# A change to a kernel

A Trainium2 kernel in raw Bass. Each change is traced through the code before it is run; then its result is given, and at the end why.

## The inputs

The reference program's inputs, by name, type and shape:

~~~text
x: float32 [6250, 256]
src: int32 [200000]
dst: int32 [200000]
edge_attr_16: float32 [200000, 16]
L0_gnn_W_l: float32 [256, 256]
L0_gnn_b_l: float32 [256]
L0_gnn_W_r: float32 [256, 256]
L0_gnn_b_r: float32 [256]
L0_gnn_W_e: float32 [16, 256]
L0_gnn_att: float32 [4, 64]
L0_gnn_W_res: float32 [256, 256]
L0_gnn_bias: float32 [256]
L0_ffn_W_gat: float32 [256, 16]
L0_ffn_att_src: float32 [4, 4]
L0_ffn_att_dst: float32 [4, 4]
L0_ffn_b_gat: float32 [16]
L0_ffn_ln_gamma: float32 [16]
L0_ffn_ln_beta: float32 [16]
L0_ffn_W1: float32 [4, 256, 512]
L0_ffn_b1: float32 [4, 512]
L0_ffn_W2: float32 [4, 512, 256]
L0_ffn_b2: float32 [4, 256]
L0_ffn_edge_index: int32 [2, 131072]
~~~

## The kernel

This version passes the check below. Parts that the changes do not touch are left out, as marked.

~~~python
import numpy as np
from contextlib import ExitStack
import concourse.bass as bass
from concourse import mybir
F32 = mybir.dt.float32
BF16 = mybir.dt.bfloat16
I32 = mybir.dt.int32
ALU = mybir.AluOpType
ACT = mybir.ActivationFunctionType
AX = mybir.AxisListType
P = 128
N = 6250
NW = 50
NP = NW * P
D = 256
H = 4
C = D // H
# ... lines 18 to 27 left out
G = 4
BE = G * P
NB = -(-EG // BE)
PPS = 7
HPS = PPS * G // 2
S = PPS * G
# ... lines 34 to 43 left out
RW = D + 2 * H + ED + 1
# ... lines 45 to 79 left out
def front(nc, x_d, w_cat, b_cat, att_d, ident_in, g_dst, g_low_d, ea_flat, stack_d, src_in, dst_in, loops_in, sign_in,
          list_d, xlx_d, res_d, xr):
    with Stage(nc, "front") as s:
# ... lines 83 to 91 left out
        cols = [s.sb(f"cols{k}", [P, 2, HC2]) for k in range(2)]
# ... lines 93 to 95 left out
        ident = s.sb("ident", [P, P])
# ... lines 97 to 136 left out
        def wait(eng, sem, value):
            if value > 0:
                eng.wait_ge(sem, value)
# ... lines 140 to 147 left out
        def _(v):
            tt, ts, stt = nc.vector.tensor_tensor, nc.vector.tensor_scalar, nc.vector.scalar_tensor_tensor
# ... lines 150 to 174 left out
            def x_rest(i):
# ... lines 176 to 179 left out
                tt(xr(pair(i), 2), xd[:, :, :], high(xd[:, :, :]), ALU.subtract).then_inc(x_thirds, 1)
# ... lines 181 to 201 left out
            def across(source, j, flip):
# ... lines 203 to 205 left out
                v.sem_inc(rows_ready, 1)
                visit(EARLY + 2 * n)
                for h in range(2):
                    v.wait_ge(lifted, 2 * n + h + 1)
                    d = 1 << (j - 1)
                    to = 0
                    if flip:
# ... lines 213 to 215 left out
                        yt = cols[to][:, h, :].rearrange("c (n u t d) -> c n u t d", u=turns, t=2, d=d)
                        for u in range(turns):
# ... lines 218 to 220 left out
                            stt(yt[:, :, u, 0, :], other, -1.0, kept, ALU.mult, ALU.min)
                            last = stt(yt[:, :, u, 1, :], other, -1.0, kept, ALU.mult, ALU.max)
                        step(v, last)
                    else:
                        exchange(pairs(cols[to][:, h, :], d), pairs(pS[h], d)[0],
                                 upper[h][:, :].rearrange("c (n d) -> c n d", d=d))
                    d //= 2
                    while d:
                        exchange(pairs(cols[1 - to][:, h, :], d), *pairs(cols[to][:, h, :], d))
                        to, d = 1 - to, d // 2
                    v.sem_inc(cols_ready, 1)
                finals.append(to)
# ... lines 233 to 280 left out
            v.sem_inc(merged, 1)
            at = across(last, 7, False)
            step(v, nc.vector.tensor_copy(loops[:, :].bitcast(F32), rows[at][:, :]))
            v.sem_inc(merged, 1)
            x_rest(STEPS - 1)
        @block.tensor
        def _(pe):
            def turn(i):
                pe.wait_ge(normed, i + 1)
                wait(pe, copied, i)
                for u in range(2):
                    for c in range(2):
                        last = nc.tensor.transpose(pT[:, (2 * u + c) * P:(2 * u + c + 1) * P],
                                                   y[:, i % 2, u, c * P:(c + 1) * P], ident[:, :])
# ... lines 295 to 304 left out
            def forth(n, h):
                for k in range(K7 // 2):
                    at = h * HC2 + k * P
                    last = nc.tensor.transpose(pS[h][:, k * P:(k + 1) * P], phases[n][:, at:at + P], ident[:, :])
                last.then_inc(crossed, 1)
            def back(n, h):
                pe.wait_ge(cols_ready, 2 * n + h + 1)
                for k in range(K7 // 2):
                    last = nc.tensor.transpose(pS[h][:, k * P:(k + 1) * P], cols[finals[n]][:, h, k * P:(k + 1) * P],
                                               ident[:, :])
# ... lines 315 to 335 left out
        def _(act):
# ... lines 337 to 360 left out
            def x_top(i):
                act.wait_ge(evicted, 2 * i + 2)
                nc.scalar.copy(xr(pair(i), 0), high(o[:, i % 2, :, 0:D])).then_inc(x_tops, 1)
            def x_second(i):
                if i >= 0:
                    act.wait_ge(x_lefts, i + 1)
                    nc.scalar.copy(xr(pair(i), 1), high(xd[:, :, :])).then_inc(x_seconds, 1)
# ... lines 368 to 394 left out
        def _(sp):
# ... lines 396 to 409 left out
            sp.dma_start(ident[:, :], ident_in).then_inc(ident_here, 16)
# ... lines 411 to 436 left out
            for k, half in enumerate((dst, loops)):
                sp.wait_ge(merged, k + 1)
                sp.dma_start(list_d[0:1, k * ET:(k + 1) * ET].rearrange("o (p n) -> (o p) n", p=P), half[:, :])\
# ... lines 440 to 448 left out
def pair_list(nc, last_d, blk_d, key_d, kval_in, ident_in, rel, ids_d, marks_d, first_d, tail_d, aux_d):
    with Stage(nc, "pairs") as s:
# ... lines 451 to 462 left out
        ident = s.sb("ident", [P, P])
# ... lines 464 to 547 left out
        def _(pool):
# ... lines 549 to 551 left out
            for k in range(KB):
                pool.indirect_dma_start(
                    out=dst[:, k, :], out_offset=None, in_=blk_d,
                    in_offset=bass.IndirectOffsetOnAxis(ap=bi[:, k:k + 1], axis=0)).then_inc(found, 16)
        @block.tensor
        def _(pe):
            pe.wait_ge(dve, marks["own"])
            pe.wait_ge(consts, 48)
            for k in range(KB):
                for g in range(G):
                    last = nc.tensor.transpose(pt[k][:, g, :], kept[:, k, g, :], ident[:, :])
                last.then_inc(turned, 1)
        @block.sync
        def _(sp):
            sp.dma_start(ident[:, :], ident_in).then_inc(consts, 16)
# ... lines 567 to 609 left out
def edges_fused(nc, xr, rel, ids_d, low_d, stack_d, rec_d, marks_d, aux_d, w_e, att_bc, split_in, odd_in, part_in, iota_in,
                ident_in, xlx_d, acc_d):
    with Stage(nc, "gnn") as s:
        ticks_sp, ticks_pool, ticks_pe = s.sem("ticks_sp"), s.sem("ticks_pool"), s.sem("ticks_pe")
        row = s.sb("row", [P, 2 * S, RW])
# ... lines 615 to 642 left out
        ident = s.sb("ident", [P, P])
        part = s.sb("part", [P, 1])
        pick = s.sb("pick", [P, 3])
        pz = [s.ps(f"pz{k}", [P, 512]) for k in range(4)]
        pa = [s.ps(f"pa{k}", [P, 512]) for k in range(2)]
        pl = s.ps("pl", [P, 512])
        pc = s.ps("pc", [P, 512])
        R = S * H
        turned_at, row_at, col_at, fac_at, back_at, top_at = 0, P, 2 * P - 2, 2 * P, 3 * P - R, 4 * P - R
        consts, setup, spread = s.sem("consts"), s.sem("setup"), s.sem("spread")
        low_here, stk_here, rec_here, hotted, agged, hots, eaed, weighed, curred, flushed = (
            s.sems(n, PPS) for n in ("low_here", "stk_here", "rec_here", "hotted", "agged", "hots", "eaed", "weighed",
                                     "curred", "flushed"))
        gathered = s.sems("gathered", HPS)
        multiplied, zadded, scaled, reduced = (s.sems(n, PPS) for n in ("multiplied", "zadded", "scaled", "reduced"))
        masked, lined, assembled, logits_turned = (
            s.sem(n) for n in ("masked", "lined", "assembled", "logits_turned"))
        lin_first = s.sem("lin_first")
        run, run_turned, kept_end, carry_rowed, carried, carry_turned, filled = (
            s.sem(n) for n in ("run", "run_turned", "kept_end", "carry_rowed", "carried", "carry_turned", "filled"))
        back, back_turned, headed, joined, join_turned, topped, gapped, marked = (
            s.sem(n) for n in ("back", "back_turned", "headed", "joined", "join_turned", "topped", "gapped", "marked"))
        exped, mark_turned, p_in, m_in = (s.sem(n) for n in ("exped", "mark_turned", "p_in", "m_in"))
        apart, faced, fac_here, scale_here, rescaled = (
            s.sem(n) for n in ("apart", "faced", "fac_here", "scale_here", "rescaled"))
        block = s.block()
        marks = {}
        LAST = NSB - 1
        def earlier(sems, j, d, b):
            n = len(sems)
            if j >= d:
                return sems[j - d], b + 1
            return sems[j - d + n], b
        def half(sems, q, b):
            if q < 0:
                q, b = q + HPS, b - 1
            return sems[q % PPS], b * 2 + (q // PPS + 1)
        def wait(eng, sem, value):
            if not (isinstance(value, int) and value <= 0):
                eng.wait_ge(sem, value)
        def slot(par, j):
            return (PPS * par + j) % 2
        def values(eng, kind, at):
            return nc.values_load_multi_w_load_instructions(
# ... lines 687 to 692 stand in the diff
            n = PPS * par + j
            ago = next(d for d in range(1, 2 * PPS) if PLACES[(n - d) % (2 * PPS)] == PLACES[n])
            return half(multiplied, 2 * (j - ago) + 1, b)
        def span(at, n):
            return slice(at, at + n) if isinstance(at, int) else bass.ds(at, n)
        odd = row[0:1, 8:10, :].rearrange("o a n -> o (a n)")[:, 0:NK]
        ident_row, keep_row = row[0:1, 1, 0:P], cur[0:1, :, :].rearrange("o a n -> o (a n)")
        def over(ap):
            return ap.rearrange("o (s h) -> o s h", h=H)
        @block.vector
        def _(v):
            tt, ts = nc.vector.tensor_tensor, nc.vector.tensor_scalar
            stt, scan = nc.vector.scalar_tensor_tensor, nc.vector.tensor_tensor_scan
            step = Chain(setup)
            v.wait_ge(consts, 15 * 16)
            step(v, nc.vector.memset(row[0:1, 1, 0:P], 1.0))
            step(v, nc.vector.memset(keep_row[:, 0:1], 0.0))
            step(v, tt(keep_row[:, 1:NK], ids[:, 1, 1:NK], ids[:, 1, 0:NK - 1], ALU.is_equal))
            marks["kept"] = step.n
            step(v, ts(row[0:1, 2:4, :].rearrange("o a n -> o (a n)")[:, 0:NK], ids[:, 1, 0:NK], -1.0, float(NW),
                       ALU.mult, ALU.add))
            dest = row[0:1, 2:4, :].rearrange("o a n -> o (a n)")
            step(v, tt(dest[:, 0:NK], dest[:, 0:NK], odd, ALU.add))
            step(v, tt(dest[:, 0:NK - 1], dest[:, 0:NK - 1], keep_row[:, 1:NK], ALU.mult))
            step(v, nc.vector.memset(dest[:, NK - 1:NK], 0.0))
            step(v, tt(ids[:, 2, 0:NK], dest[:, 0:NK], ids[:, 1, 0:NK], ALU.add))
            wf, wt = row[:, 0, 0:WL], row[:, 4, 0:WL]
            linear_columns(nc, v, step, wf, att[:, :], z[:, 0, 0:D])
            step(v, ts(att[:, :], att[:, :], 1.0 - SLOPE, None, ALU.mult))
            parts = [row[:, 5 + k, 0:WL] for k in range(3)]
            for k in range(3):
                step(v, nc.vector.tensor_copy(we[:, :], wf))
                step(v, nc.vector.tensor_copy(parts[k], we[:, :]))
                if k < 2:
                    step(v, tt(wf, wf, parts[k], ALU.subtract))
            step(v, ts(wt, parts[0], pick[:, 0:1], None, ALU.mult))
            step(v, stt(wt, parts[1], pick[:, 1:2], wt, ALU.mult, ALU.add))
            step(v, stt(we[:, :], parts[2], pick[:, 2:3], wt, ALU.mult, ALU.add))
            v.wait_ge(spread, 1)
            step(v, nc.vector.tensor_copy(keep[:, :], pz[0][:, 0:NK]))
            step(v, nc.vector.memset(row[:, :, RW - 1:RW], 1.0))
            step(v, nc.vector.memset(cur[:, :, :], 0.0))
            step(v, nc.vector.memset(resc[:, :], 0.0))
            step(v, nc.vector.memset(ends[:, :, :], -BIG))
            step(v, nc.vector.memset(heads[:, :], -BIG))
            step(v, nc.vector.memset(fac[:, 0, :], 0.0))
            step(v, nc.vector.memset(fac[:, 1, :], -1.0))
            marks["ready"] = step.n
            def low_hot(b, par, j):
                g = place(par, j)
                v.wait_ge(low_here[j], (b + 1) * 16)
                wait(v, *freed_by(par, j, b))
                ts(hot_t[:, g, :], low[:, j, :], part[:, 0:1], None, ALU.is_equal).then_inc(hotted[j], 1)
            def halves(ap):
                return ap.rearrange("p (t n) -> p t n", t=2)
            def add(b, par, q):
                v.wait_ge(gathered[q], (b + 1) * 32)
                wait(v, *half(multiplied, q, b))
                wait(v, *half(reduced, q - 2, b))
# ... lines 752 to 760 stand in the diff
                nc.vector.tensor_reduce(lg[:, par, 2 * H * q:2 * H * (q + 1)],
                                        z[:, q % 2, :].rearrange("p (h c) -> p h c", c=C), AX.X, ALU.add)\
                    .then_inc(reduced[q % PPS], 1)
            def linear_part(b, par):
                tt(lin[:, :].rearrange("p (s h) -> p s h", h=H), pl[:, 0:R].rearrange("p (s h) -> p s h", h=H),
                   row[:, S * par:S * par + S, D:WL], ALU.add).then_inc(lined, 1)
            def assemble(c, par):
                wait(v, *half(reduced, HPS - 1, c))
                v.wait_ge(lined, c + 1)
                tt(lg[:, par, :], lg[:, par, :], lin[:, :], ALU.add).then_inc(assembled, 1)
            turned = pc[0:R, turned_at:turned_at + P]
            start_of, pen_of, pen_back = mark[:, 0:P], mark[:, P:2 * P], mark[:, P + 1:2 * P + 1]
            def keep_end(c, par):
                nc.vector.tensor_copy(ends[:, par, 0:H], ends[:, 1 - par, R:R + H]).then_inc(kept_end, 1)
            def run_forward(c):
                v.wait_ge(logits_turned, c + 1)
                v.wait_ge(masked, (c + 1) * 32)
                scan(fwd[:, :], pen_of, turned, -BIG, ALU.add, ALU.max).then_inc(run, 1)
            def carry_rows(c, par):
                v.wait_ge(run_turned, c + 1)
                tails = over(pc[0:1, row_at:row_at + R])
                for h in range(H):
                    last = scan(over(ends[:, par, :])[:, 1:, h], over(aux[:, 1, 0:R])[:, :, h], tails[:, :, h],
                                ends[:, 1 - par, R + h:R + h + 1], ALU.add, ALU.max)
                last.then_inc(carry_rowed, 1)
                v.wait_ge(carry_rowed, c + 1)
                v.wait_ge(kept_end, c + 1)
                tt(line[:, 0, :], ends[:, par, 0:R], aux[:, 0, 0:R], ALU.add).then_inc(carried, 1)
            def fill(c):
                v.wait_ge(carry_turned, c + 1)
                scan(fwd[:, :], pen_of, turned, pc[0:R, col_at:col_at + 1], ALU.add, ALU.max).then_inc(filled, 1)
            def run_back(c):
                v.wait_ge(filled, c + 1)
                scan(bwd[:, ::-1], pen_back[:, ::-1], fwd[:, ::-1], -BIG, ALU.add, ALU.max).then_inc(back, 1)
            def join_rows(c, par):
                v.wait_ge(back_turned, c + 1)
                firsts = over(pc[0:1, row_at:row_at + R])
                for h in range(H):
                    last = scan(over(heads[:, 0:R])[:, ::-1, h], over(aux[:, 2, 0:R])[:, ::-1, h],
                                firsts[:, ::-1, h], -BIG, ALU.add, ALU.max)
                last.then_inc(headed, 1)
                v.wait_ge(headed, c + 1)
                tt(line[:, 1, :], heads[:, H:R + H], aux[:, 0, H:R + H], ALU.add).then_inc(joined, 1)
                tt(fac[:, 0, 0:H], ends[:, par, 0:H], heads[:, 0:H], ALU.subtract).then_inc(apart, 1)
                ts(fac[:, 1, H:2 * H], aux[:, 3, 0:H], -1.0, None, ALU.mult)
                v.wait_ge(apart, c + 1)
                tt(fac[:, 0, 0:H], fac[:, 0, 0:H], aux[:, 3, 0:H], ALU.mult).then_inc(faced, 1)
            def tops(c):
                v.wait_ge(join_turned, c + 1)
                scan(top[:, ::-1], pen_back[:, ::-1], fwd[:, ::-1], pc[0:R, col_at + 1:col_at + 2], ALU.add, ALU.max)\
                    .then_inc(topped, 1)
            def gaps(c):
                v.wait_ge(topped, c + 1)
                stt(gap[:, :], top[:, :], FLOOR, turned, ALU.max, ALU.subtract).then_inc(gapped, 1)
                tt(mk[:, :], top[:, :], start_of, ALU.mult).then_inc(marked, 1)
            def node_hot(c, par, j):
                sem, value = earlier(agged, j, 2, c)
                v.wait_ge(sem, value + 1)
                k = bass.ds(c * PPS + j, 1)
                at = rel[:, k, :].rearrange("p o g -> p (o g)")
                tt(hot[:, slot(par, j), :, :], iota[:, :].unsqueeze(1).to_broadcast([P, G, P]),
                   at.unsqueeze(2).to_broadcast([P, G, P]), ALU.is_equal).then_inc(hots[j], 1)
            def rescale(c):
                v.wait_ge(curred[PPS - 1], c + 1)
                v.wait_ge(scale_here, c + 1)
                old = cur[:, PPS - 1, :]
                tt(resc[:, 0:D].rearrange("p (h n) -> p h n", h=H), old[:, 0:D].rearrange("p (h n) -> p h n", h=H),
                   scale[:, 0:H].unsqueeze(2).to_broadcast([P, H, C]), ALU.mult)
                tt(resc[:, D:D + 2 * H], old[:, D:D + 2 * H], scale[:, :], ALU.mult)
                nc.vector.tensor_copy(resc[:, D + 2 * H:], old[:, D + 2 * H:]).then_inc(rescaled, 1)
            def collect(c, par, j):
                g = slot(par, j)
                v.wait_ge(agged[j], c + 2)
                v.wait_ge(flushed[j], (c + 1) * 16)
                if j:
                    v.wait_ge(curred[j - 1], c + 2)
                else:
                    v.wait_ge(rescaled, c + 1)
                stt(cur[:, j, :], cur[:, j - 1, :] if j else resc[:, :], keep[:, bass.ds(c * PPS + j, 1)], pa[g][:, 0:RW],
                    ALU.mult, ALU.add).then_inc(curred[j], 1)
            COLLECT, COLLECT_LATE = {9: 0, 11: 1, 13: 2}, {1: 3, 3: 4, 5: 5, 7: 6}
            HOT, HOT_LATE = {5: 0, 8: 1, 10: 2, 12: 3}, {0: 4, 2: 5, 4: 6}
            def period(b, par, ahead=True, front=True, back=True, late=True):
                c, was = b - 1, 1 - par
                for q in range(HPS):
                    if front:
                        j = q // 2 + 2
                        if q % 2 == 0 and j < PPS:
# ... lines 849 to 855 stand in the diff
                    elif q and front:
                        sums(b, par, q - 1)
                    if back:
                        if q == 1:
                            run_forward(c)
                        elif q == 2:
                            carry_rows(c, was)
                        elif q == 3:
                            fill(c)
                        elif q == 4:
                            join_rows(c, was)
                        elif q == 5:
                            tops(c)
                        elif q == 8:
                            rescale(c)
# ... lines 871 to 877 stand in the diff
                        if q == 0:
                            keep_end(c, was)
                        elif q == 3:
                            run_back(c)
                        elif q == 5:
                            gaps(c)
                        if q in HOT:
                            node_hot(c, was, HOT[q])
                    if late and q in HOT_LATE:
                        node_hot(b - 2, par, HOT_LATE[q])
                if front:
                    linear_part(b, par)
            for j in range(PPS):
                v.sem_inc(curred[j], 1)
            low_hot(0, 0, 0)
            low_hot(0, 0, 1)
            period(0, 0, back=False, late=False)
            period(1, 1, late=False)
            with v.Fori(0, (LAST - 2) // 2) as i:
                period(i * 2 + 2, 0)
                period(i * 2 + 3, 1)
            period(LAST, 0, ahead=False)
            period(NSB, 1, front=False)
            period(NSB + 1, 0, front=False, back=False)
        @block.sync
        def _(sp):
            for k in range(8):
                sp.dma_start(row[16 * k:16 * k + 16, 0, 0:D], w_e).then_inc(consts, 16)
            sp.dma_start(att[:, :], att_bc.to_broadcast([P, D])).then_inc(consts, 16)
            sp.dma_start(ids[0:1, 0:2, :], ids_d[:, 0:NK + PPS].rearrange("(o j) n -> o j n", o=1)).then_inc(consts, 16)
            sp.dma_start(iota[:, :], iota_in.to_broadcast([P, P])).then_inc(consts, 16)
            sp.dma_start(ident[:, :], ident_in).then_inc(consts, 16)
            sp.dma_start(pick[:, :], split_in).then_inc(consts, 16)
            sp.dma_start(odd, odd_in).then_inc(consts, 16)
            with nc.allow_non_contiguous_dma(reason="one word of a partition"):
                sp.dma_start(part[:, :], part_in).then_inc(consts, 16)
            sp.wait_ge(consts, 15 * 16)
            def load_low(b, j, at):
                wait(sp, hotted[j], b)
                sp.sem_inc(ticks_sp, 1)
                sp.dma_start(low[:, j, :], low_d[:, bass.ds(at * BE, BE)].to_broadcast([P, BE]))\
                    .then_inc(low_here[j], 16)
            def load_stack(b, par, j, at):
                g = place(par, j)
                wait(sp, *freed_by(par, j, b))
                sp.sem_inc(ticks_sp, 1)
                if j == next(n for n in range(1, PPS) if place(par, n) == place(par, 0)):
                    sp.wait_ge(lin_first, b + 1)
                    sp.sem_inc(ticks_sp, 1)
                sp.dma_start(stk[0:96, g, :], bass.AP(tensor=stack_d.tensor, offset=stack_d.offset,
                                                      ap=[[0, 2], [SW, 3 * ED], [1, SW]])
                             [:, :, bass.ds(at * BE, BE)]).then_inc(stk_here[j], 16)
                sp.dma_start(stk[96:128, g, :], stack_d[0:2 * ED, bass.ds(at * BE, BE)]).then_inc(stk_here[j], 16)
            def load_rec(b, j, at):
                for q in (2 * j, 2 * j + 1):
                    wait(sp, gathered[q], b * 32)
                    sp.sem_inc(ticks_sp, 1)
                wait(sp, eaed[j], b)
                sp.sem_inc(ticks_sp, 1)
                sp.dma_start(rec[:, j, :], rec_d[bass.ds(at, 1), :, :].rearrange("o p n -> (o p) n"))\
                    .then_inc(rec_here[j], 16)
            def load_marks(b):
                wait(sp, marked, b)
                sp.sem_inc(ticks_sp, 1)
# ... lines 942 to 944 left out
            def flush(c, j, to):
                sp.wait_ge(curred[j], c + 2)
                sp.sem_inc(ticks_sp, 1)
                sp.dma_start(acc_d[bass.ds(to * P, P), :], cur[:, j, :]).then_inc(flushed[j], 16)
            def period(b, par, ahead=True, back=True, late=True):
                at = values(sp, 0, span(b * PPS + 3, PPS + 4 if ahead else 4))
                first = (b - 1) * PPS - (5 if late else 0)
                for m in range(PPS):
# ... lines 953 to 959 left out
                    if m == 0 and back:
                        to = values(sp, 2, span(first, 7 if late else 2))
                    if m < 5 and late:
                        flush(b - 2, m + 2, to[m])
                    elif m >= 5 and back:
                        flush(b - 1, m - 5, to[m - 7])
# ... lines 966 to 968 left out
            for j in range(PPS):
                sp.sem_inc(flushed[j], 16)
# ... lines 971 to 977 left out
            period(1, 1, late=False)
            with sp.Fori(0, (LAST - 2) // 2) as i:
                period(i * 2 + 2, 0)
                period(i * 2 + 3, 1)
            period(LAST, 0, ahead=False)
            to = values(sp, 2, span(LAST * PPS - 5, PPS + 5))
            for k in range(PPS + 5):
                flush(LAST - 1 + (k + 2) // PPS, (k + 2) % PPS, to[k])
            for j in range(PPS):
                sp.wait_ge(flushed[j], 16 * (NSB + 1))
        @block.gpsimd
        def _(pool):
            def period(b, par):
                for j in range(PPS):
                    pool.wait_ge(rec_here[j], (b + 1) * 16)
                    wait(pool, agged[j], b)
                    pool.sem_inc(ticks_pool, 1)
                    for t in range(G):
                        pool.indirect_dma_start(
                            out=row[:, S * par + G * j + t, 0:WL], out_offset=None, in_=xlx_d,
                            in_offset=bass.IndirectOffsetOnAxis(ap=rec[:, j, t:t + 1], axis=0))\
                            .then_inc(gathered[2 * j + t // 2], 16)
            pool.wait_ge(setup, marks["ready"])
            period(0, 0)
            with pool.Fori(0, LAST // 2) as i:
                period(i * 2 + 1, 1)
                period(i * 2 + 2, 0)
        @block.tensor
        def _(pe):
            def linear(par, q, t):
                at = (q % 2 * 2 + t) * P
                to = (2 * q + t) * H
                return nc.tensor.matmul(pl[:, to:to + H], stk[:, place(par, q // 2), at:at + P], we[:, D:WL],
                                        start=True, stop=True)
            def first_linear(b, par):
                wait(pe, lined, b)
                for q in range(2):
                    for t in range(2):
                        last = linear(par, q, t)
                last.then_inc(lin_first, 1)
            def front(b, par, q, window):
                j = q // 2
                g = place(par, j)
# ... lines 1021 to 1027 stand in the diff
                    cols = slice(t * D, (t + 1) * D)
                    if j:
                        linear(par, q, t)
                    nc.tensor.matmul(to[:, cols], stk[:, g, at], we[:, 0:D], start=True, stop=False)
# ... lines 1032 to 1038 stand in the diff
                pe.wait_ge(weighed[j], c + 1)
                pe.wait_ge(hots[j], c + 1)
                pe.wait_ge(m_in, c + 1)
                sem, value = earlier(curred, j, 2, c)
                pe.wait_ge(sem, value + 1)
                for t in range(G):
                    last = nc.tensor.matmul(pa[g][:, 0:RW], hot[:, g, t, :], row[:, S * par + G * j + t, :],
                                            start=(t == 0), stop=(t == G - 1))
                last.then_inc(agged[j], 1)
            def chain(c, par, q):
                if q == 0:
                    pe.wait_ge(assembled, c + 1)
                    nc.tensor.transpose(pc[0:R, turned_at:turned_at + P], lg[:, par, :], ident[:, :])\
                        .then_inc(logits_turned, 1)
                elif q == 1:
                    pe.wait_ge(run, c + 1)
                    nc.tensor.transpose(pc[0:1, row_at:row_at + R], fwd[:, P - 1:P], ident[0:R, 0:R])\
                        .then_inc(run_turned, 1)
                elif q == 2:
                    pe.wait_ge(carried, c + 1)
                    pe.sem_inc(ticks_pe, 1)
                    nc.tensor.transpose(pc[0:R, col_at:col_at + 1], line[:, 0, :], ident[0:1, 0:1])\
                        .then_inc(carry_turned, 1)
                elif q == 3:
                    pe.wait_ge(back, c + 1)
                    nc.tensor.transpose(pc[0:1, row_at:row_at + R], bwd[:, 0:1], ident[0:R, 0:R])\
                        .then_inc(back_turned, 1)
                elif q == 4:
                    pe.wait_ge(joined, c + 1)
                    pe.sem_inc(ticks_pe, 1)
                    nc.tensor.transpose(pc[0:R, col_at + 1:col_at + 2], line[:, 1, :], ident[0:1, 0:1])\
                        .then_inc(join_turned, 1)
                elif q == 6:
                    pe.wait_ge(marked, c + 1)
                    pe.wait_ge(hots[0], c + 1)
                    pe.wait_ge(fac_here, c + 1)
                    first = hot[0:1, slot(par, 0), 0, :]
                    nc.tensor.matmul(pc[:, fac_at:fac_at + 2 * H], first, fac[:, 0, :], start=True, stop=False)
                    nc.tensor.matmul(pc[:, fac_at:fac_at + 2 * H], first, fac[:, 1, :], start=False, stop=True)
                    pe.wait_ge(exped, c + 1)
                    nc.tensor.transpose(pc[:, back_at:back_at + R], ex[:, :], ident[0:R, 0:R])
                    nc.tensor.transpose(pc[:, top_at:top_at + R], mk[:, :], ident[0:R, 0:R]).then_inc(mark_turned, 1)
            SUMS, SUMS_LATE = {8: 0, 10: 1, 12: 2}, {0: 3, 2: 4, 4: 5, 6: 6}
            def period(b, par, ahead=True, front_=True, back=True, late=True):
# ... lines 1083 to 1086 left out
                for q in range(HPS):
                    f = q + 2
                    if front_ and f < HPS:
                        front(b, par, f, windows[f // 2 - 1])
                    elif front_ and ahead:
                        front(b + 1, 1 - par, f - HPS, windows[PPS - 1])
# ... lines 1093 to 1100 left out
            nc.tensor.matmul(pz[0][:, 0:NK], ident_row[0:1, :], keep_row[0:1, 0:NK], start=True, stop=True)\
                .then_inc(spread, 1)
            pe.wait_ge(setup, marks["ready"])
            for j in range(PPS):
                pe.sem_inc(agged[j], 1)
            window = values(pe, 1, slice(0, 1))
            front(0, 0, 0, window[0])
            front(0, 0, 1, window[0])
# ... lines 1109 to 1117 left out
        def _(act):
            def edge_part(b, par, j):
# ... lines 1120 to 1122 left out
                nc.scalar.copy(row[:, at:at + G, D + 2 * H:RW - 1],
                               rec[:, j, G:].bitcast(F32).rearrange("p (t n) -> p t n", t=G)).then_inc(eaed[j], 1)
            def weigh(c, par, j):
                act.wait_ge(p_in, c + 1)
                for t in range(G):
                    at = S * par + G * j + t
                    for h in range(H):
                        cols = slice(h * C, (h + 1) * C)
                        last = nc.scalar.activation(row[:, at, cols], row[:, at, cols], ACT.Copy,
                                                    scale=row[:, at, D + h:D + h + 1])
# ... lines 1133 to 1138 left out
            def weights(c, par):
                half = slice(S * par, S * par + S)
                act.wait_ge(mark_turned, c + 1)
                nc.scalar.copy(row[:, half, D:D + H], pc[:, back_at:back_at + R].rearrange("p (s h) -> p s h", h=H))\
                    .then_inc(p_in, 1)
                nc.scalar.copy(row[:, half, D + H:D + 2 * H],
# ... lines 1145 to 1148 left out
            def period(b, par, ahead=True, front=True, back=True, late=True):
                for q in range(HPS):
# ... lines 1151 to 1174 left out
def nodes_after(nc, acc_d, xlx_d, xr, res_d, x_d, w_e, sel_in, att_bc, w_gat, asrc_bc, adst_bc, ident_in, yT, x2_d,
                tab_d, list_d, sub_d, bound_in, pos_d):
    with Stage(nc, "after") as s:
# ... lines 1178 to 1183 left out
        ident = s.sb("ident", [P, P])
# ... lines 1185 to 1226 left out
        consts, summed, dve, la_turned, la_here = (
            s.sem(n) for n in ("consts", "summed", "dve", "la_turned", "la_here"))
        xl_here, vals_here, res_here, xx_here = (s.sems(n, R) for n in ("xl_here", "vals_here", "res_here", "xx_here"))
        projected, zadded, scaled, reduced, exped = (
            s.sem(n) for n in ("projected", "zadded", "scaled", "reduced", "exped"))
# ... lines 1232 to 1242 left out
        def wait(eng, sem, value):
            if value > 0:
                eng.wait_ge(sem, value)
# ... lines 1246 to 1248 left out
        def _(v):
            tt, ts, stt = nc.vector.tensor_tensor, nc.vector.tensor_scalar, nc.vector.scalar_tensor_tensor
# ... lines 1251 to 1257 left out
            def below(firsts, to, cmp, at):
                n = firsts.shape[2]
                step(v, tt(cmp, firsts, limit[:, at].unsqueeze(2).to_broadcast([P, firsts.shape[1], n]), ALU.is_lt))
                step(v, nc.vector.tensor_reduce(to[:, at], cmp, AX.X, ALU.add))
# ... lines 1262 to 1277 left out
            step(v, nc.vector.tensor_copy(identb[:, :], ident[:, :]))
# ... lines 1279 to 1284 left out
            v.wait_ge(summed, 16)
# ... lines 1286 to 1289 left out
            def score(i):
                v.wait_ge(zadded, i + 1)
                stt(z[:, i % 2, :, :], z[:, i % 2, :, :], 0.0, att[:, :].unsqueeze(1).to_broadcast([P, 2, D]),
                    ALU.max, ALU.mult).then_inc(scaled, 1)
            def total(i):
                v.wait_ge(scaled, i + 1)
                nc.vector.tensor_reduce(slf[:, 2 * i:2 * i + 2, :].rearrange("p w h -> p (w h)"),
                                        z[:, i % 2, :, :].rearrange("p w (h c) -> p (w h) c", h=H), AX.X, ALU.add)\
                    .then_inc(reduced, 1)
            for i in range(STEPS):
                v.wait_ge(projected, i + 1)
                v.wait_ge(xl_here[i % R], 16 * (i // R + 1))
                wait(v, reduced, i - 1)
                tt(lin[:, 2 * i:2 * i + 2, :], pE[i % 2][:, :, D:WL], xl[:, i % R, :, D:], ALU.add)
                tt(z[:, i % 2, :, :], pE[i % 2][:, :, 0:D], xl[:, i % R, :, 0:D], ALU.add).then_inc(zadded, 1)
                if i:
                    total(i - 1)
                score(i)
            total(STEPS - 1)
            v.wait_ge(reduced, STEPS)
# ... lines 1310 to 1327 left out
            step(v, stt(base[:, :], count[:, :], -1.0, base[:, :], ALU.add, ALU.add))
# ... lines 1329 to 1331 left out
            def add_self(i):
                v.wait_ge(resed, i + 1)
                v.wait_ge(xl_here[i % R], 16 * (before(i) + i // R + 1))
                for u in range(2):
                    for h in range(H):
                        cols = slice(h * C, (h + 1) * C)
                        last = stt(o[:, i % 2, u, cols], xl[:, i % R, u, cols], both[:, 1, 2 * i + u, h:h + 1],
                                   t[:, i % 2, u, cols], ALU.mult, ALU.add)
                last.then_inc(selfed, 1)
            def above(i):
                v.wait_ge(selfed, i + 1)
                v.wait_ge(lowered, i + 1)
                stt(r[:, i % 2, :, :], o[:, i % 2, :, :], 0.0, xx[:, i % R, :, :], ALU.max, ALU.add).then_inc(raised, 1)
            def join(i):
# ... lines 1346 to 1349 left out
                stt(x2[:, i % X2, :, :], o[:, i % 2, :, :], 1.0, r[:, i % 2, :, :], ALU.min, ALU.add).then_inc(joined, 1)
# ... lines 1351 to 1360 left out
            def shift(g):
# ... lines 1362 to 1365 left out
                stt(nm[:, at], mv[:, at, 0], -1.0, sd[:, at], ALU.mult, ALU.mult).then_inc(shifted, 1)
# ... lines 1367 to 1392 left out
        def _(sp):
# ... lines 1394 to 1406 left out
            sp.dma_start(ident[:, :], ident_in).then_inc(ident_here, 16)
            sp.dma_start(side[:, :, :], acc_d[0:NP, D:].rearrange("(w p) n -> p w n", p=P)).then_inc(summed, 16)
# ... lines 1409 to 1427 left out
            for i in range(R, STEPS):
                sp.wait_ge(zadded, i - R + 1)
                load_xl(i)
            for i in range(R):
                sp.wait_ge(zadded, i + R * (before(i) - 1) + 1)
# ... lines 1433 to 1450 left out
        def _(pool):
            pool.wait_ge(subbed, 16)
            pool.wait_ge(dve, marks["rows"])
            for w in range(NW):
                pool.indirect_dma_start(out=got[:, w, 0:LA], out_offset=None, in_=sub_d,
                                        in_offset=bass.IndirectOffsetOnAxis(ap=part2[:, w:w + 1], axis=0))\
                    .then_inc(found2, 16)
            parts = list_d[0:1, 0:P * LA * LB].rearrange("o (r n) -> (o r) n", n=LB)
            for i in range(STEPS):
# ... lines 1460 to 1465 left out
                for w in (2 * i, 2 * i + 1):
                    pool.indirect_dma_start(out=got[:, w, :], out_offset=None, in_=parts,
                                            in_offset=bass.IndirectOffsetOnAxis(ap=part3[:, w:w + 1], axis=0))\
                        .then_inc(found3, 16)
        @block.scalar
        def _(act):
# ... lines 1472 to 1477 left out
            def weigh(i):
                act.wait_ge(vals_here[i % R], 16 * (i // R + 1))
                wait(act, selfed, i - 1)
                for u in range(2):
                    for h in range(H):
                        cols = slice(h * C, (h + 1) * C)
                        last = nc.scalar.activation(t[:, i % 2, u, cols], vals[:, i % R, u, cols], ACT.Copy,
# ... lines 1485 to 1524 left out
        def _(pe):
            pe.wait_ge(sub_here, 32)
            pe.wait_ge(ident_here, 16)
            nc.tensor.transpose(pT[0][:, 0:P], sub[:, 0:1].bitcast(F32).to_broadcast([P, P]), ident[:, :])\
# ... lines 1529 to 1531 left out
            for g in range(PARTS):
                last = nc.tensor.transpose(flat[:, g * P:(g + 1) * P],
                                           la[:, 8 * g:8 * g + 8, :].rearrange("p w n -> p (w n)"), ident[:, :])
            last.then_inc(la_turned, 1)
            pe.wait_ge(la_here, 1)
            for i in range(STEPS):
                wait(pe, zadded, i - 1)
                for u in range(2):
                    w = 2 * i + u
                    nc.tensor.matmul(pE[i % 2][:, u, 0:WL], laT[:, w // 8, :], we[:, w % 8, :], start=True, stop=False)
                    for k in range(3):
                        last = nc.tensor.matmul(pE[i % 2][:, u, 0:D], identb[:, :], xr(w, k), start=False, stop=(k == 2))
                last.then_inc(projected, 1)
            def turn(i):
                pe.wait_ge(normed, i + 1)
                wait(pe, copied, i - 1)
                for u in range(2):
                    for c in range(2):
                        last = nc.tensor.transpose(pT[i % 2][:, (2 * u + c) * P:(2 * u + c + 1) * P],
                                                   y[:, i % 2, u, c * P:(c + 1) * P], ident[:, :])
# ... lines 1552 to 1565 left out
def gate_rows_and_experts(nc, list_d, tab_d, state_d, yT, w1_d, b1_d, w2_d, b2_d, z_d):
    with Stage(nc, "gate") as s:
# ... lines 1568 to 1606 left out
        def columns(ap, k, w=LB):
            return ap[:, k * w:(k + 1) * w] if isinstance(k, int) else ap[:, bass.ds(k * w, w)]
        def wait(eng, sem, value):
            if not (isinstance(value, int) and value <= 0):
                eng.wait_ge(sem, value)
        @block.vector
        def _(v):
            tt, ts = nc.vector.tensor_tensor, nc.vector.tensor_scalar
            stt, scan = nc.vector.scalar_tensor_tensor, nc.vector.tensor_tensor_scan
# ... lines 1616 to 1621 left out
            step(v, stt(keep[:, :], keys[:, :], 1.0, head[:, :], ALU.add, ALU.mult))
            step(v, stt(want[:, :], low[:, :], -1.0, keep[:, :], ALU.add, ALU.add))
# ... lines 1624 to 1628 left out
            for j in range(NX * 2):
                v.sem_inc(biased[j], 1)
                if j % 2:
                    v.sem_inc(down[j], 1)
# ... lines 1633 to 1642 left out
            def largest(k, u, i, more=True):
# ... lines 1644 to 1659 left out
                stt(e[:, :, :], e[:, :, :], SLOPE, e[:, :, :], ALU.mult, ALU.max).then_inc(c_e, 1)
# ... lines 1661 to 1713 left out
        def _(pool):
            def chunk(u, i):
                pool.wait_ge(decoded[u], i + 1)
                pool.sem_inc(ticks_pool, 1)
                wait(pool, used[u], i)
                pool.sem_inc(ticks_pool, 1)
                for w in range(W):
                    pool.indirect_dma_start(
                        out=tg[:, u, w * TW:(w + 1) * TW], out_offset=None, in_=tab_d,
                        in_offset=bass.IndirectOffsetOnAxis(ap=idx[:, u, w:w + 1], axis=0)).then_inc(got[u], 16)
            pool.wait_ge(dve, marks["first"])
            pool.indirect_dma_start(out=own[:, :], out_offset=None, in_=tab_d,
                                    in_offset=bass.IndirectOffsetOnAxis(ap=keys[:, 0:1], axis=0)).then_inc(owned, 16)
# ... lines 1727 to 1733 left out
        def _(sp):
            def store(k, u, i):
                sp.wait_ge(topped[u], i + 1)
                sp.sem_inc(ticks_sp, 1)
                sp.wait_ge(stated[u], i + 1)
                sp.sem_inc(ticks_sp, 1)
                to = state_d.rearrange("(p f) c -> p (f c)", p=P)
                sp.dma_start(columns(to, k, W * TW), state[:, u, :, :].rearrange("p w c -> p (w c)"))\
# ... lines 1742 to 1750 left out
        def _(pe):
            pe.wait_ge(weights, 16 * (2 * NX + 2))
            with pe.Fori(0, NW // 2) as i:
                def rise(e):
                    for f in range(e * FB, (e + 1) * FB):
                        pe.wait_ge(hidden[(f - 4) % (NX * FB)], i + (2 if f >= 4 else 1))
                        for c in range(2):
                            last = nc.tensor.matmul(pU[f % 4][:, 0:2 * P].rearrange("p (w n) -> p w n", w=2),
                                                    w1[:, c, f * P:(f + 1) * P], yT[:, bass.ds(i * 2, 2), c, :],
# ... lines 1760 to 1777 left out
        def _(act):
# ... lines 1779 to 1788 left out
            for f in range(NX * FB):
                act.sem_inc(hidden[f], 1)
            for e in range(NX):
                act.sem_inc(z_out[e], 16)
# ... lines 1793 to 1798 left out
            def body(i):
# ... lines 1800 to 1804 left out
                for e in range(NX):
                    act.wait_ge(biased[e * 2 + 1], i + 2)
                    act.dma_start(z_d[e, bass.ds(i * 2 * P, 2 * P), :].rearrange("(w p) n -> p w n", p=P),
# ... lines 1808 to 1819 left out
def node_ends(nc, list_d, state_d, pos_d, iota_in, ident_in, facc, buf):
    with Stage(nc, "ends") as s:
# ... lines 1822 to 1833 left out
        ident = s.sb("ident", [P, P])
# ... lines 1835 to 1857 left out
        def _(sp):
            sp.dma_start(pos[:, :], pos_d).then_inc(here, 16)
            sp.dma_start(edge[:, :], state_d.rearrange("(p f) c -> p f c", p=P)[:, T - 1, :]).then_inc(here, 16)
            with nc.allow_non_contiguous_dma(reason="one word of a partition"):
                for k, at in enumerate((0, T - 1, T)):
                    sp.dma_start(kk[:, k:k + 1], bass.AP(tensor=list_d.tensor, offset=list_d.offset + at,
                                                         ap=[[T, P], [1, 1]])).then_inc(here, 16)
            sp.dma_start(iota[:, :], iota_in.to_broadcast([P, P])).then_inc(here, 16)
            sp.dma_start(ident[:, :], ident_in).then_inc(here, 16)
# ... lines 1867 to 1869 left out
        def _(pool):
            pool.wait_ge(here, 112)
            for w in range(NW):
                pool.indirect_dma_start(out=nd[:, w, :], out_offset=None, in_=state_d,
                                        in_offset=bass.IndirectOffsetOnAxis(ap=pos[:, w:w + 1], axis=0))\
                    .then_inc(found, 16)
        @block.vector
        def _(v):
            tt, ts = nc.vector.tensor_tensor, nc.vector.tensor_scalar
            stt, scan = nc.vector.scalar_tensor_tensor, nc.vector.tensor_tensor_scan
# ... lines 1880 to 1893 left out
            step(v, stt(valid[:, :], kd[:, 0:1], 1.0, valid[:, :], ALU.add, ALU.mult))
# ... lines 1895 to 1944 left out
        def _(pe):
            pe.wait_ge(dve, marks["wide"])
            for k in range(3):
                last = nc.tensor.transpose(pF[:, k, :], wide[:, k, :], ident[:, :])
            last.then_inc(turned, 1)
            pe.wait_ge(dve, marks["give"])
            for k in range(2):
                last = nc.tensor.transpose(pB[:, k, :], give[:, k, :], ident[0:V, 0:V])
# ... lines 1953 to 1965 left out
def gate_weights(nc, acc, g, b_gat, gam, bet, below_in):
    with Stage(nc, "gatew") as s:
# ... lines 1968 to 1992 left out
        def _(v):
            step = Chain(dve)
            tt, ts = nc.vector.tensor_tensor, nc.vector.tensor_scalar
            def row(k):
# ... lines 1997 to 2006 left out
            step(v, tt(a[:, :, :], a[:, :, :], row(0), ALU.add))
# ... lines 2008 to 2017 left out
            step(v, tt(a[:, :, :], a[:, :, :], row(1), ALU.mult))
            step(v, tt(a[:, :, :], a[:, :, :], row(2), ALU.add))
# ... lines 2020 to 2094 left out
def build(nc, a, out_d):
# ... lines 2096 to 2109 left out
    with nc.sbuf_tensor("xr_ab", [P, NW, 2, D], BF16) as xr_ab:
        yT = xr_ab[:, :, :, :].rearrange("p w k n -> p (w k n)").bitcast(F32)\
            .rearrange("p (w c n) -> p w c n", w=NW, c=2)
        with nc.sbuf_tensor("xr_c", [P, NW, D], BF16) as xr_c:
            def xr(w, k):
                return xr_ab[:, w, k, :] if k < 2 else xr_c[:, w, :]
            front(nc, a["x"], a["w_cat"], a["b_cat"], a["att"], a["ident"], a["dst_lin"], g_low_d, a["ea_flat"], stack_d,
                  a["f_src"], a["f_dst"], a["loops"], a["sign"], list_d, xlx_d, res_d, xr)
            with nc.sbuf_tensor("rel", [P, KB, P, G], BF16) as rel:
                pair_list(nc, a["last"], a["dst_blk"], key_d, a["gval"], a["ident"], rel, ids_d, marks_d, heads_d,
                          tails_d, aux_d)
                edges_fused(nc, xr, rel[:, :, :, :].rearrange("p k n g -> p (k n) g"), ids_d, g_low_d, stack_d,
                            a["rec"], marks_d, aux_d, a["w_e"], a["att"], a["split"], a["odd"],
                            a["part"], a["iota"], a["ident"], xlx_d, acc_d)
            nodes_after(nc, acc_d, xlx_d, xr, res_d, a["x"], a["w_e"], a["sel"], a["att"], a["w_gat"],
                        a["att_src"], a["att_dst"], a["ident"], yT, x2_d, tab_d, list_d, sub_d, a["bound"], pos_d)
        gate_rows_and_experts(nc, list_d, tab_d, state_d, yT, a["w1"], a["b1"], a["w2"], a["b2"], z_d)
    with Stage(nc, "mix") as m:
        buf = Blend(m, x2_d, z_d)
        with nc.sbuf_tensor("gates", [P, NW, NX], F32) as g:
            with nc.sbuf_tensor("facc", [P, NW, H + HX], F32) as facc:
                node_ends(nc, list_d, state_d, pos_d, a["iota"], a["ident"], facc, buf)
                gate_weights(nc, facc, g, a["b_gat"], a["gamma"], a["beta"], a["below"])
            mix(nc, m, buf, g, out_d)
def lay_out(v):
# ... lines 2135 to 2150 left out
    row = np.arange(P, dtype=np.float32)
    return {
# ... lines 2153 to 2166 left out
        "ident": np.eye(P, dtype=np.float32), "iota": row[None], "part": row[:, None],
# ... lines 2168 to 2184 left out
~~~

## The check

Each version is built for the chip and then run in the instruction-level simulator with its race detector on. The run must end, and the outputs must be finite and agree with the reference within bounds. A version can fail by a data race, a semaphore race, a deadlock, NaN or inf, wrong values, a read of memory that it has not written, or a refusal by the build. The simulator fills memory that was never written with NaN and refuses most reads of bytes that still belong to an earlier tile.

## Change 1, to the kernel above

~~~diff
--- before.py
+++ after.py
@@ -687,6 +687,7 @@
                 ids[0:1, kind, at], engines=[eng.engine], min_val=0, max_val=(NB - 1, NW - 1, NW + PPS - 1)[kind],
                 skip_runtime_bounds_check_because="the list of pairs clamps its blocks and windows")[1]
         PLACES = [n % 3 for n in range(2 * PPS)]
+        IN_BANK = (3, 7, 11)
         def place(par, j):
             return PLACES[PPS * par + j]
         def freed_by(par, j, b):
@@ -752,9 +753,15 @@
                 at = S * par + 2 * q
                 tt(halves(z[:, q % 2, :]), halves(pz[(HPS * par + q) % 4][:, :]), row[:, at:at + 2, 0:D],
                    ALU.add).then_inc(zadded[q % PPS], 1)
-            def score(b, q):
-                wait(v, *half(zadded, q, b))
-                stt(halves(z[:, q % 2, :]), halves(z[:, q % 2, :]), 0.0,
+            def score(b, par, q):
+                if q in IN_BANK:
+                    wait(v, *half(multiplied, q, b))
+                    wait(v, *half(reduced, q - 2, b))
+                    summed = pz[(HPS * par + q) % 4][:, :]
+                else:
+                    wait(v, *half(zadded, q, b))
+                    summed = z[:, q % 2, :]
+                stt(halves(z[:, q % 2, :]), halves(summed), 0.0,
                     att[:, :].unsqueeze(1).to_broadcast([P, 2, D]), ALU.max, ALU.mult).then_inc(scaled[q % PPS], 1)
             def sums(b, par, q):
                 wait(v, *half(scaled, q, b))
@@ -849,7 +856,10 @@
                             low_hot(b, par, j)
                         elif q % 2 == 0 and ahead:
                             low_hot(b + 1, 1 - par, j - PPS)
-                        add(b, par, q)
+                        if q in IN_BANK:
+                            v.sem_inc(zadded[q % PPS], 1)
+                        else:
+                            add(b, par, q)
                     if q == 0 and back:
                         sums(c, was, HPS - 1)
                         assemble(c, was)
@@ -871,7 +881,7 @@
                         elif q in COLLECT:
                             collect(c, was, COLLECT[q])
                     if front:
-                        score(b, q)
+                        score(b, par, q)
                     if late and q in COLLECT_LATE:
                         collect(b - 2, par, COLLECT_LATE[q])
                     if back:
@@ -1021,7 +1031,7 @@
                 if q % 2 == 0:
                     pe.wait_ge(stk_here[j], (b + 1) * 32)
                     pe.wait_ge(hotted[j], b + 1)
-                wait(pe, *half(zadded, q - 4, b))
+                wait(pe, *half(scaled if (q - 4) % HPS in IN_BANK else zadded, q - 4, b))
                 to = pz[(HPS * par + q) % 4]
                 for t in range(2):
                     at = slice((q % 2 * 2 + t) * P, (q % 2 * 2 + t + 1) * P)
@@ -1032,7 +1042,12 @@
                     for k in range(3):
                         last = nc.tensor.matmul(
                             to[:, cols], hot_t[:, g, at],
-                            xr(bass.ds(window, 1), k).rearrange("p o n -> p (o n)"), start=False, stop=(k == 2))
+                            xr(bass.ds(window, 1), k).rearrange("p o n -> p (o n)"), start=False,
+                            stop=(k == 2 and q not in IN_BANK))
+                    if q in IN_BANK:
+                        pe.wait_ge(gathered[q], (b + 1) * 32)
+                        last = nc.tensor.matmul(to[:, cols], ident[:, :], row[:, S * par + 2 * q + t, 0:D],
+                                                start=False, stop=True)
                 last.then_inc(multiplied[q % PPS], 1)
             def gather_sums(c, par, j):
                 g = slot(par, j)
~~~

### Trace

1. Hunks in the diff's order.
 - a: `IN_BANK = (3, 7, 11)`, a Python tuple of half-slots q. HPS = 7*4//2 = 14.
 - b: `score` gains `par`. For IN_BANK it waits on `multiplied` and `reduced` and reads a `pz` bank.
 - c: in DVE `period`, `add` becomes `v.sem_inc(zadded[q % PPS], 1)` for IN_BANK.
 - d: the call passes `par`.
 - e: PE `front` waits on `scaled` instead of `zadded` where (q-4)%14 is in IN_BANK.
 - f: for IN_BANK, PE waits on `gathered[q]` and adds an identity matmul of `row` into `pz`, and `stop` moves to it.

2. Removed waits. The old `add` held `gathered[q]`, `multiplied` and `reduced(q-2)`. `score` now holds the last two. `gathered[q]` moves to PE: `pe.wait_ge(gathered[q], (b + 1) * 32)`. Each `gathered` semaphore gets two DMAs of 16 per block, so (b+1)*32 is the full count.

3. Row indices. The pool writes slot S*par+4j+t and signals `gathered[2 * j + t // 2]`. For q=3 (j=1) that is t=2,3, slots 6 and 7; the matmul reads 2q+t = 6 and 7. For q=11 (j=5) both give 22 and 23. The column range 0:D lies inside the gathered 0:WL. The bytes are written before the read.

4. Does DVE still read other gathered columns without that wait? `linear_part` reads `row[:, S * par:S * par + S, D:WL]` for all 28 slots, including 6, 7, 14, 15, 22 and 23. It runs after `score(b, par, 11)`, which waits on `multiplied` for q=11. That increment sits on `last`, now the t=1 identity matmul, issued after PE's wait on `gathered[11]`. The same chain serves q=3 and 7, so the DMA is ordered before the DVE read.

5. Operands. `ident` and `row` are made by the same kind of `s.sb` call with no dtype printed. `ident` already serves fp32 transposes, and `row` is already a moving operand RW wide in `gather_sums`; here it is 256 wide. K=128, and the output `to[:, cols]` is 256 fp32 = 1 KiB of a 2 KiB bank. The new stt has one PSUM input (`pz`) and one SBUF input (`att`); the Trainium skill's PSUM page allows one PSUM tensor input to VectorE. `halves` gives [P,2,256] on both sides.

6. Accumulation. For t=0: `we` with start, three xr matmuls, then the identity with stop. Only then does t=1 begin with start=True on the other columns. The skill's PSUM page says such a start clears the bits of the whole bank and leaves the data. Could it spoil t=0? Nothing more is added to t=0 after its identity matmul, so its finished sum stays. `linear` writes `pl`, another bank.

7. Bank reuse. Bank = (14*par+q)%4. In par 0, q=3 uses bank 3 and q=7 reuses it. `front(7)` waits on `half(scaled, 3, b)` = `scaled[3]` >= 2b+1, met by `score(3)`, the only DVE reader of that bank. `front(11)` waits on `scaled[0]` >= 2b+2 (q=7). `front(b+1, 1)`: q-4=-3, (-3)%14=11 is in IN_BANK, and `half` turns it into q=11 of block b, `scaled[4]` >= 2b+2. In par 1, q=1 has bank 15%4=3, the same as q=11 in par 0. For b=0 the value is 0 and the wait is skipped, with nothing earlier in the bank but the setup copy of `pz[0]`, which `marks["ready"]` covers. No reader overlaps a PE write.

8. `zadded` counts. Index 3 is shared by q=3 and 10, index 0 by 0 and 7, index 4 by 4 and 11. Without the new increment q=10's 2b+2 would never be reached; `sem_inc` restores two per block. A sequencer increment does not wait for earlier DVE work, so could it overtake a pending add on its semaphore? Before q=7, `score(0)` waits for `zadded[0]` >= 2b+1, so q=0's add has finished. Before q=11, `score(4)` does so; before q=3 of b+1, `score(10)` of b does. Nobody printed waits for the values of q=3, 7 or 11 as evidence of data.

9. Could a later increment pass a wait still pending on PE? PE waits for q=0's value at `front(4)`. DVE reaches q=7's `sem_inc` after `add(6)`, which needs `multiplied[6]`, issued after `front(4)`. Likewise q=11 follows `add(10)`, and PE's wait for q=4 is in `front(8)`; q=3 of b+1 follows `add(2)`, after PE's wait for q=10 in `front(b+1, 0)`. The order holds for all three.

10. The z slots. `score(3)` writes z[1] after `reduced` of q=1, put out by `sums(1)` at loop turn 2. `add(5)` writes z[1] after `reduced` of q=3. `sums(3)` waits on `scaled[3]`. The skipped add leaves no reader of stale z.

11. `row` reuse. ACT's `weigh` overwrites 0:D after `p_in`, which follows `mark_turned` on PE, issued after the whole block's fronts; matmuls complete in program order by the skill's PSUM page. The pool refills block b+2 only after `agged[j]` of block b, also later on PE.

12. Deadlock: PE now blocks on a gather. In period b, f=3 is at q=1, f=7 at q=5, f=11 at q=9. The pool's `agged[j]` >= b means block b-2's sum. j=1: PE period b-1, q=10. j=3: period b, q=0. j=5: period b, q=4. All precede the blocked fronts. At b=0 and b=1 the initial `sem_inc(agged[j], 1)` suffices.

13. SP feeds the gathers through `rec`. Its flushes include m=1: j=3 (DVE q=1), m=2: j=4 (q=3), m=5: `flush(b-1, 0)` (DVE q=9). The order of loads is in lines left out, but `span(b * PPS + 3, ...)` shows at least three entries of lead. At that least lead, rec j=3 comes at m=0 and j=5 at m=2, behind flushes needing only PE q=2 or earlier. `eaed` refers to the previous block; ACT's loop is partly left out.

14. DVE against PE. `front(7)` at PE q=5 needs `score(3)`, which follows `fill(c)` (PE chain q=2). `front(11)` at PE q=9 needs `score(7)`, which follows `tops` (chain 4) and `collect` j=5 (PE q=4). `front(b+1, 1)` at PE q=13 needs `score(11)`, which follows `collect` j=1 at DVE q=11 (PE q=10) and `rescale` at 8 (via PE chain 6). In return `score(3)`, `score(7)` and `score(11)` need PE q=1, 5 and 9. Every edge points to an earlier PE turn, so no cycle forms.

15. The last blocks: `period(NSB, 1, front=False)` calls neither `score` nor `add`, and PE fronts for b+1 have q 0 and 1 only. Counts match.

16. Weighing. No fault was found. The riskiest new access is the PE read of `row` within the accumulation, closed by `pe.wait_ge(gathered[q], (b + 1) * 32)`; the next is DVE's read of `pz`, closed by PE's wait on `scaled`. What remains is the left-out ACT and SP order. The forecast is a pass.

Verdict before the run: it passes the check (chance of passing: 85 in 100).

### Result

The version passed the check. It also gave the right result on a Trainium2 chip.

## Why change 1 passed

A near version deadlocked:

~~~text
DeadlockException: Deadlock detected!
simulate(): machine quiescent with 11 timeline(s) still parked — deadlock:
  Core 0: DVE waits for an instruction of its own.
  The program has branches, so an instruction said to be still to come may never run.
  Core 0: DVE is stuck at I-3499 (TensorScalarPtr, kernel.py:764): gnn_zadded3 (Sem200) is 1 and must be >= 2. DVE I-3668 (TensorTensor, kernel.py:754) would add 1, but comes 98 instructions after this wait, on the same engine; 3 more instructions would add to it.
[cut]
~~~

From that version to this one:

~~~diff
--- before.py
+++ after.py
@@ -857,5 +857,7 @@
                         elif q % 2 == 0 and ahead:
                             low_hot(b + 1, 1 - par, j - PPS)
-                        if q not in IN_BANK:
+                        if q in IN_BANK:
+                            v.sem_inc(zadded[q % PPS], 1)
+                        else:
                             add(b, par, q)
                     if q == 0 and back:
~~~

The easiest place to break was the bookkeeping of `zadded`, since a semaphore is shared by two half-slots (`q % PPS`). For q=10 in block 0, `half(zadded, 10, 0)` gives `zadded[3]` and 0*2 + (10//7 + 1) = 2. `add(10)` supplies one of the two; the other belonged to `add(3)`, which no longer runs. `v.sem_inc(zadded[q % PPS], 1)` replaces it.

The near version lacks that line. Its message says DVE's TensorScalarPtr found `gnn_zadded3` at 1 and needed 2, and that the next add, a TensorTensor, comes 98 instructions later on the same engine. This is likely `score` for q=10 of block 0, with the later add being block 1's `add(10)`. In-order DVE cannot reach it.

The data orders that `add` carried are kept elsewhere: `pe.wait_ge(gathered[q], (b + 1) * 32)` before PE reads `row`, `multiplied` and `reduced` in `score`, and PE's wait on `scaled` before a bank that DVE read in place is rewritten.

The deciding rule, that a cumulative count must still be supplied when one producer is removed, comes from the code; the message shows it.

The trace in hindsight. The forecast was right, and step 8 decided it: it named q=10's 2b+2 as unreachable without the increment, which the near version's deadlock shows at b=0 (1 against 2). Step 7 has a false detail: "nothing earlier in the bank but the setup copy of `pz[0]`" follows the case b=0, q=1, whose bank is (14*0+1)%4 = 1, so the copy from `pz[0]` is in another bank. The other recounted values hold. Step 13 rests on left-out lines: the lead of three is inferred from `span(b * PPS + 3, ...)`, and ACT's loop is not printed; step 14 also depends on the left-out ACT order. The runs settle these doubts for this version: no cycle appeared in the simulator, and the chip gave the right result.

To carry over. When one of several producers sharing a cumulative semaphore is removed, recompute each remaining wait's threshold from the increments left, and check that a replacement increment cannot overtake a wait still pending; then find where each wait of the removed block has gone.
